# A change to a kernel

A Trainium2 kernel in raw Bass. Each change is traced through the code before it is run; then its result is given, and at the end why.

## The inputs

The reference program's inputs, by name, type and shape:

~~~text
x: float32 [4096, 128]
adj: float32 [4096, 4096]
L0_gnn_kernel: float32 [128, 128]
L0_gnn_bias: float32 [128]
L0_gnn_beta: float32 [4096]
L1_gnn_H_v: float32 [128, 1]
L2_gnn_W: float32 [128, 256]
L2_gnn_b: float32 [128]
L3_gnn_Wq: float32 [128, 128]
L3_gnn_bq: float32 [128]
L3_gnn_Wk: float32 [128, 128]
L3_gnn_bk: float32 [128]
L3_gnn_Wv: float32 [128, 128]
L3_gnn_bv: float32 [128]
L3_gnn_Ws: float32 [128, 128]
L3_gnn_bs: float32 [128]
L3_gnn_Wb: float32 [384, 1]
~~~

## The kernel

This version passes the check below. Parts that the changes do not touch are left out, as marked.

~~~python
from contextlib import ExitStack
import numpy as np
import concourse.bass as bass
from concourse import mybir
F32 = mybir.dt.float32
BF16 = mybir.dt.bfloat16
I32 = mybir.dt.int32
ALU = mybir.AluOpType
ACT = mybir.ActivationFunctionType
AX = mybir.AxisListType
P = 128
N = 4096
T = N // P
NB = 8
BW = N // NB
TB = BW // P
NQ = 4
MQ = T // NQ
H = 4
C = P // H
NC = N // P
QC = 4
QW = QC * P
NP = N // QW
QUADS = T * NP
NBUF = 3
STEPS = -(-QUADS // NBUF)
BEHIND = NBUF + 1
ZERO_ROW = NB * P * T * TB
EPS = 1e-5
NEG = -1e30
FLOOR = 1.5e38
SCALE = float(np.float32(1.0) / np.float32(np.sqrt(C)))
def build(nc, x, adj_rows, k0, b0, beta, hv, w2, b2, wq, bq, wkvs, bkvs, wb, out, h1_table, h2_table, kv_table, adj_table):
    ctx = ExitStack()
    with ctx:
        def sb(name, shape, dt=F32):
            return ctx.enter_context(nc.sbuf_tensor(name, shape, dt))
        def sem(name):
            return ctx.enter_context(nc.semaphore(name))
        x_sb = sb("x_sb", [P, T, P])
        h_sb = sb("h_sb", [P, T, P])
        stats = sb("stats", [P, T, 6])
# ... lines 44 to 50 left out
        w2_sb = sb("w2_sb", [P, 2, P])
# ... lines 52 to 58 left out
        wb_bc = sb("wb_bc", [P, 3 * P])
        hv_bc = sb("hv_bc", [P, P])
        hmask = sb("hmask", [P, H])
        h_t = sb("h_t", [P, 2, P + 1])
        hT = sb("hT", [P, 2, P])
        aggT = sb("aggT", [P, BW])
        tiny = sb("tiny", [P, 1])
        work = sb("work", [P, 31240])
        tri = sb("tri", [P, P], BF16)
        ones_b = sb("ones_b", [P, P], BF16)
# ... lines 69 to 91 left out
        steps = sb("steps", [P, 1])
        stepsi = sb("stepsi", [P, 1], I32)
        qnum = sb("qnum", [P, 3])
        qnum1 = sb("qnum1", [P, 3])
        qcmp = sb("qcmp", [P, 3, T])
        qval = sb("qval", [P, 4, 3])
        qdiag = sb("qdiag", [P, 3, P])
        quad_col = sb("quad_col", [P, 3 * P], I32)
        quad_tile = sb("quad_tile", [P, 3 * P], I32)
        quad_last = sb("quad_last", [P, 3 * P], I32)
        quad_first = sb("quad_first", [P, 3 * P])
        cap = sb("cap", [P, 3 * P])
        idxf = sb("idxf", [P, 2, NC])
# ... lines 105 to 109 left out
        upd = work[:, 22528:23040].rearrange("p (t f) -> p t f", t=TB)
# ... lines 111 to 122 left out
        e1 = e[:, :, 0, :]
        eT = work[:, 12800:14848].rearrange("p (c h n) -> p c h n", c=QC, h=H)
        kT = work[:, 14848:15360]
        acc, outT, o, dif, fin, hmean, sm, aggS = (work[:, 15360 + P * n:15360 + P * n + P] for n in range(8))
        qz = work[:, 16384:17920].rearrange("p (b h n) -> p b h n", b=NBUF, h=H)
        junk = work[:, 24576:24704]
        kvrow = work[:, 24704:25216].rearrange("p (b f) -> p b f", b=2)
        qT = work[:, 20480:24576]
        xr = h_sb
        ps = ctx.enter_context(nc.psum_tensor("ps", [P, 8, 512], F32))
        ld = sem("ld")
# ... lines 134 to 143 left out
        link_q = sem("link_q")
# ... lines 145 to 158 left out
        link_e = {k: sem(f"link_e{k}") for k in (1, 2, 3)}
        state_reset = {k: sem(f"state_reset{k}") for k in (1, 2, 3)}
# ... lines 161 to 164 left out
        e_ready = {k: sem(f"e_ready{k}") for k in (1, 3)}
# ... lines 166 to 170 left out
        pv_read = {k: sem(f"pv_read{k}") for k in (1, 2, 3)}
        w_done = sem("w_done")
        w_read = sem("w_read")
        agg_ready = sem("agg_ready")
        qz_ready = sem("qz_ready")
        kT_done = sem("kT_done")
        kT_out = sem("kT_out")
        agT_done = sem("agT_done")
# ... lines 179 to 183 left out
        z_ready = sem("z_ready")
        ez_ready = sem("ez_ready")
# ... lines 186 to 215 left out
        link_u = sem("link_u")
        ht_copied = sem("ht_copied")
        NLD = 16
# ... lines 219 to 222 left out
        def settle(eng):
            eng.nop(nofuse=True)
# ... lines 225 to 233 left out
            def ahead(self, n):
                turn = self.turn + (self.b + n) // NBUF if (self.b + n) // NBUF else self.turn
                return Quad(turn, (self.b + n) % NBUF)
        def each_quad(eng, body):
            last = eng.value_load(stepsi[0:1, 0:1], min_val=1, max_val=STEPS)
            with eng.Fori(0, last) as i:
                for b in range(NBUF):
                    body(Quad(i, b))
            return last
        def adj_loaded(eng, k, g):
            eng.wait_ge(ac_full[k][g.b], 16 * (g.turn + 1))
        def nodes_gathered(eng, k, g):
            eng.wait_ge(hg_full[k][g.b], 16 * QC * (g.turn + 1))
        def quad_value(eng, table, q, most):
            return eng.value_load(table[0:1, bass.ds(q, 1)], min_val=0, max_val=most)
# ... lines 249 to 257 left out
            def end(self):
                assert self.n == self.per, self.n
        @block.sync
        def _(sp):
# ... lines 262 to 315 left out
            store_rows(1)
            sp.wait_ge(tables_ready, 1)
            sp.wait_ge(ag_all, 1)
            load_adj(1)
            store_rows(2)
            load_adj(2)
            store_rows(3)
            load_adj(3)
            with sp.Fori(0, 4) as i:
                sp.wait_ge(state_reset[3], 8 * i + 10)
                sp.dma_start(out[bass.ds(i * (N // 4), N // 4), :].rearrange("(t p) f -> p t f", p=P),
                             x_sb[:, bass.ds(8 * i, 8), :]).then_inc(fin_out, 16)
            sp.wait_ge(fin_out, 64)
        @block.gpsimd
        def _(pool):
            for s in primed:
                pool.sem_inc(s, 1)
            nc.gpsimd.iota(iota_s[:, :, :], [[1, P], [0, T]], 0, 0, True).then_inc(iotas, 1)
            nc.gpsimd.iota(iota_c[:, :, :], [[1, NC], [0, T]], 0, 0, True).then_inc(iotas, 1)
            nc.gpsimd.iota(iota_m[:, :], [[1, T]], 0, 0, True).then_inc(iotas, 1)
# ... lines 336 to 420 left out
        def _(act):
            def normalise(k):
                act.wait_ge(var_ready[k], 1)
                nc.scalar.activation(lnw[:, 3, :], lnw[:, 2, :], ACT.Sqrt).then_inc(std_ready[k], 1)
                act.wait_ge(ln_ready[k], 1)
                def relu(t, b):
                    if k in (0, 2, 3):
                        wait(act, tr_done[k], t - 1)
                    if k == 0:
                        wait(act, ht_copied, t - 1)
                    if k == 1:
                        wait(act, mean_done, t - 1)
                    if k in (1, 2) and not isinstance(t, int):
                        act.wait_ge(row_stored[k][b], 8 * (t - b))
                    nc.scalar.activation(h_t[:, b, 0:P], x_sb[:, t, :], ACT.Relu, bias=nmean[:, bass.ds(t, 1)],
                                         scale=rstd[:, bass.ds(t, 1)]).then_inc(ht_ready[k], 1)
                each_tile(act, relu)
            def use_exp():
                nc.scalar.activation(tiny[:, 0:1], ones[:, 0:1], ACT.Exp)
# ... lines 440 to 454 left out
            def turned1(g):
                act.wait_ge(eT_done[1], g.q + 2)
                act.wait_ge(pv_done[1], g.q + 2)
                nc.scalar.activation(eT[:, :, 0, :], ps[:, 3, :].rearrange("p (c n) -> p c n", c=QC),
                                     ACT.Copy).then_inc(eT_out[1], 1)
            def step1(g):
                turned1(g)
                exps1(g.ahead(1))
            use_exp()
            act.wait_ge(tables_ready, 1)
            exps1(Quad(0, 0))
            each_quad(act, step1)
            normalise(2)
            normalise(3)
            def keys(g):
                q, b = g.q, g.b
                act.wait_ge(kT_done, q + 2)
                act.wait_ge(s_done, H * q + 1)
                nc.scalar.activation(kT[:, :], ps[:, 0, :], ACT.Copy).then_inc(kT_out, 1)
            grown3, nbest3, alpha3, part3 = (sm[:, 12 * n + 12:12 * n + 24].rearrange("p (b h) -> p b h", b=NBUF)
                                             for n in range(1, 5))
# ... lines 476 to 483 left out
            def step3(g):
                q = g.q
                keys(g.ahead(1))
                for c in (0, 2):
                    act.wait_ge(eT_done[3], QC * q + c + 2)
                    act.wait_ge(pv_done[3], q + 2)
                    nc.scalar.activation(eT[:, c, :, :], ps[:, 5, :].rearrange("p (h n) -> p h n", h=H),
                                         ACT.Copy).then_inc(eT_out[3], 1)
                exps3(g.ahead(1))
                act.wait_ge(pv_done[3], q + 3)
                act.wait_ge(o_done, q + 1)
                nc.scalar.activation(outT[:, :], ps[:, 7, 0:P], ACT.Copy).then_inc(oT_out, 1)
                with act.If(quad_value(act, quad_last, q, 1) == 1):
                    act.wait_ge(z_ready, quad_value(act, quad_tile, q, T - 1) + 1)
                    nc.scalar.activation(sm[:, 87:88], sm[:, 86:87], ACT.Exp, scale=-1.0).then_inc(ez_ready, 1)
            use_exp()
            keys(Quad(0, 0))
            exps3(Quad(0, 0))
            each_quad(act, step3)
        @block.vector
        def _(dve):
            dve.wait_ge(ld, 16 * NLD)
            dve.wait_ge(cst, 7)
# ... lines 507 to 611 left out
                                               ALU.add).then_inc(list_read, 1)
                link.end()
            def number_quads():
                link = Link(dve, link_q, 20)
                ends_in = ends[:, 1:T + 1].rearrange("p (a t) -> p a t", a=1).to_broadcast([P, 3, T])
                nums = qnum[:, :].rearrange("p (c a) -> p c a", a=1).to_broadcast([P, 3, T])
                tile, begin, col, last = (qval[:, n, :] for n in range(4))
                link(nc.vector.tensor_tensor(qcmp[:, :, :], ends_in, nums, ALU.is_le))
                link(nc.vector.tensor_reduce(tile, qcmp[:, :, :], AX.X, ALU.add))
                link(nc.vector.tensor_tensor(qcmp[:, :, :], ends_in, qcmp[:, :, :], ALU.mult))
                link(nc.vector.tensor_reduce(begin, qcmp[:, :, :], AX.X, ALU.max))
                link(nc.vector.tensor_scalar(qnum1[:, :], qnum[:, :], 1.0, None, ALU.add))
                link(nc.vector.tensor_tensor(qcmp[:, :, :], ends_in, qnum1[:, :].rearrange("p (c a) -> p c a", a=1)
                                             .to_broadcast([P, 3, T]), ALU.is_equal))
                link(nc.vector.tensor_reduce(last, qcmp[:, :, :], AX.X, ALU.max))
                link(nc.vector.tensor_tensor(col, qnum[:, :], begin, ALU.subtract))
                link(nc.vector.tensor_scalar(col, col, float(QC), None, ALU.mult))
                link(nc.vector.scalar_tensor_tensor(col, tile, float(NC), col, ALU.mult, ALU.add))
                link(nc.vector.tensor_scalar(col, col, float(T * NC), None, ALU.min))
                link(nc.vector.tensor_scalar(tile, tile, float(T - 1), None, ALU.min))
                first = begin
                link(nc.vector.tensor_tensor(first, qnum[:, :], begin, ALU.is_equal))
                for n, (v, table) in enumerate(((col, quad_col), (tile, quad_tile), (last, quad_last),
                                                (first, quad_first))):
                    if n:
                        dve.wait_ge(qv_done, n)
                    for c in range(3):
                        ins = nc.vector.tensor_scalar(qdiag[:, c, :], ident[:, :], v[:, c:c + 1], None, ALU.mult)
                    ins.then_inc(qv_ready, 1)
                    dve.wait_ge(qv_done, n + 1)
                    link(nc.vector.tensor_copy(table[:, :], ps[:, 1, 0:3 * P]))
                link(nc.vector.tensor_scalar(cap[:, :], quad_first[:, :], -2.0 * FLOOR, FLOOR, ALU.mult, ALU.add))
                link(nc.vector.tensor_scalar(step_at[:, :], step_at[:, :], ends[:, T:T + 1], None, ALU.is_lt))
                link(nc.vector.tensor_reduce(steps[:, :], step_at[:, :], AX.X, ALU.add))
                link.end()
                nc.vector.tensor_copy(stepsi[:, :], steps[:, :]).then_inc(tables_ready, 1)
                dve.wait_ge(tables_ready, 1)
# ... lines 649 to 704 left out
            lists(NB - 1, 3)
            nc.vector.tensor_scalar(bounds[:, T + 1:T + 2], ends[:, T:T + 1], float(BEHIND), None, ALU.add).then_inc(bounds_ready, 1)
            dve.wait_ge(bounds_ready, 2)
            moments(1, NB)
            node_terms(1)
            number_quads()
            want, total = sm[:, 0:1], sm[:, 1:2]
            best, grown, nbest, alpha, part = (sm[:, 3 + NBUF * n:3 + NBUF * n + NBUF] for n in range(5))
            rden, some, none = (sm[:, 20 + n:21 + n] for n in range(3))
            def reset(k, turn):
                nc.vector.memset(acc, 0.0)
                nc.vector.memset(sm[:, 1:2] if k == 1 else sm[:, 4:8], 0.0).then_inc(state_reset[k], 1)
                dve.wait_ge(state_reset[k], turn + 2)
                settle(dve)
            def logits(g):
                q, b = g.q, g.b
                adj_loaded(dve, 1, g)
                nodes_gathered(dve, 1, g)
                dve.wait_ge(lgT_ready, q + 1)
                wait(dve, lg_done, q)
                link = Link(dve, link_a, 1, q)
                link(nc.vector.tensor_scalar(neg, ac[:, b, :, :].rearrange("p c n -> p (c n)"), 0.0, NEG,
                                             ALU.is_equal, ALU.mult))
                link.end()
                for c in range(QC):
                    ins = nc.vector.scalar_tensor_tensor(lgT[:, b, c, :], ac[:, b, c, :], hg1[:, b, c, P:P + 1],
                                                         neg[:, c * P:(c + 1) * P], ALU.mult, ALU.add)
                ins.then_inc(lgT_ready, 1)
            def maxima(g):
                q, b = g.q, g.b
                old = best[:, (b - 1) % NBUF:(b - 1) % NBUF + 1]
                capped = cap[:, bass.ds(q, 1)]
                dve.wait_ge(lg_done, q + 2)
                link = Link(dve, link_m[1], 2, q)
                link(nc.vector.tensor_reduce(want, ps[:, b, :], AX.X, ALU.max))
                link(nc.vector.scalar_tensor_tensor(best[:, b:b + 1], old, capped, want, ALU.min, ALU.max))
                link.end()
                nc.vector.scalar_tensor_tensor(grown[:, b:b + 1], old, capped, best[:, b:b + 1], ALU.min, ALU.subtract)
                nc.vector.tensor_scalar(nbest[:, b:b + 1], best[:, b:b + 1], -1.0, None, ALU.mult).then_inc(mx_ready[1], 1)
            def add_up(g):
                q, b = g.q, g.b
                dve.wait_ge(al_ready[1], q + 2)
                dve.wait_ge(e_ready[1], q + 3)
                nc.vector.scalar_tensor_tensor(total, total, alpha[:, b:b + 1], part[:, b:b + 1], ALU.mult, ALU.add)
                dve.wait_ge(pv_done[1], q + 3)
                nc.vector.scalar_tensor_tensor(acc, acc, alpha[:, b:b + 1], ps[:, 4 + b, 0:P], ALU.mult,
                                               ALU.add).then_inc(pv_read[1], 1)
                dve.wait_ge(pv_read[1], q + 3)
                settle(dve)
            def finish1(t, b):
                link = Link(dve, link_e[1], 7, t)
                link(nc.vector.reciprocal(rden, total))
                link(nc.vector.tensor_scalar(some, best[:, b:b + 1], 0.5 * NEG, None, ALU.is_gt))
                link(nc.vector.tensor_tensor(rden, rden, some, ALU.mult))
                link(nc.vector.tensor_scalar(none, some, -1.0, 1.0, ALU.mult, ALU.add))
                link(nc.vector.scalar_tensor_tensor(fin, acc, rden, x_sb[:, t, :], ALU.mult, ALU.add))
                link(nc.vector.scalar_tensor_tensor(o, hmean, none, fin, ALU.mult, ALU.add))
                nc.vector.bn_stats(stats[:, t, :], o)
                link(nc.vector.tensor_copy(x_sb[:, t, :], o))
                link.end()
                reset(1, t + 1)
            def step1(g):
                q, b = g.q, g.b
                logits(g.ahead(1))
                maxima(g.ahead(1))
                add_up(g)
                with dve.If(quad_value(dve, quad_last, q, 1) == 1):
                    finish1(quad_value(dve, quad_tile, q, T - 1), b)
            dve.wait_ge(mean_done, T + 1)
            nc.vector.tensor_scalar(hmean, ps[:, 6, 0:P], 1.0 / N, None, ALU.mult).then_inc(post_done[1], 1)
            dve.wait_ge(post_done[1], T + 1)
            nc.vector.memset(best[:, NBUF - 1:NBUF], 0.0)
            reset(1, 0)
            logits(Quad(0, 0))
            maxima(Quad(0, 0))
            each_quad(dve, step1)
            dve.wait_ge(state_reset[1], T + 2)
            moments(2, None)
            node_terms(2)
            def step2(g):
                q, b = g.q, g.b
                dve.wait_ge(pv_done[2], q + 3)
                dve.wait_ge(state_reset[2], quad_value(dve, quad_tile, q, T - 1) + 2)
                nc.vector.tensor_tensor(acc, acc, ps[:, b, 0:P], ALU.add).then_inc(pv_read[2], 1)
                dve.wait_ge(pv_read[2], q + 3)
                settle(dve)
                with dve.If(quad_value(dve, quad_last, q, 1) == 1):
                    t = quad_value(dve, quad_tile, q, T - 1)
                    link = Link(dve, link_e[2], 2, t)
                    dve.wait_ge(w_done, t + 1)
                    nc.vector.tensor_copy(aggS, acc).then_inc(agg_ready, 1)
                    dve.wait_ge(agg_ready, t + 2)
                    nc.vector.memset(acc, 0.0).then_inc(state_reset[2], 1)
                    dve.wait_ge(w_done, t + 2)
                    link(nc.vector.tensor_tensor(fin, ps[:, 3, 0:P], selfterm[:, t, :], ALU.add))
                    link(nc.vector.scalar_tensor_tensor(o, fin, 0.0, x_sb[:, t, :], ALU.max, ALU.add))
                    nc.vector.bn_stats(stats[:, t, :], o)
                    link.end()
                    nc.vector.tensor_copy(x_sb[:, t, :], o).then_inc(w_read, 1)
            nc.vector.memset(acc, 0.0).then_inc(state_reset[2], 1)
            each_quad(dve, step2)
            dve.wait_ge(w_read, T + 1)
            moments(3, None)
            node_terms(3)
            total3 = sm[:, 4:8]
            best3, grown3, nbest3, alpha3, part3, want3 = (
                sm[:, 12 * n + 12:12 * n + 24].rearrange("p (b h) -> p b h", b=NBUF) for n in range(6))
            z = [sm[:, 84 + n:85 + n] for n in range(3)]
            ez, nb_, some3, rl = sm[:, 87:88], sm[:, 88:89], sm[:, 92:96], sm[:, 96:100]
            per_head = (lambda v: v.rearrange("p (h a) -> p h a", a=1).to_broadcast([P, H, C]))
            def queries(g):
                q, b = g.q, g.b
                t = 0 if isinstance(q, int) else quad_value(dve, quad_tile, q, T - 1)
                if not isinstance(q, int):
                    dve.wait_ge(s_done, H * q - 2 * H + 1)
                nc.vector.tensor_tensor(qz[:, b, :, :], qT[:, bass.ds(t * P, P)].rearrange("p (a n) -> p a n", a=1)
                                        .to_broadcast([P, H, P]), hmask[:, :].rearrange("p (h a) -> p h a", a=1)
                                        .to_broadcast([P, H, P]), ALU.mult).then_inc(qz_ready, 1)
            def mask3(g):
                dve.wait_ge(agT_done, g.q + 2)
                dve.wait_ge(s_read, H * g.q + 1)
                nc.vector.tensor_scalar(neg, ps[:, 1, :], 0.0, NEG, ALU.is_equal, ALU.mult).then_inc(neg_ready, 1)
                dve.wait_ge(neg_ready, g.q + 2)
            def scores(g, heads):
                q, b = g.q, g.b
                if not isinstance(q, int):
                    dve.wait_ge(eT_done[3], QC * q - QC + 1)
                for h in heads:
                    dve.wait_ge(s_done, H * q + h + 2)
                    settle(dve)
                    nc.vector.tensor_tensor_reduce(out=e[:, b, h, :], in0=ps[:, 2 + h % 3, :], in1=neg, scale=1.0,
                                                   scalar=-3.0e38, op0=ALU.add, op1=ALU.max,
                                                   accum_out=want3[:, b, h:h + 1]).then_inc(s_read, 1)
            def maxima3(g):
# ... lines 839 to 845 left out
                nc.vector.scalar_tensor_tensor(grown3[:, b, :], old, capped, best3[:, b, :], ALU.min, ALU.subtract)
                nc.vector.tensor_scalar(nbest3[:, b, :], best3[:, b, :], -SCALE, None, ALU.mult).then_inc(mx_ready[3], 1)
            def turned3(g, c):
                dve.wait_ge(eT_done[3], QC * g.q + c + 2)
                dve.wait_ge(pv_done[3], g.q + 2)
                nc.vector.tensor_copy(eT[:, c, :, :], ps[:, 6, :].rearrange("p (h n) -> p h n", h=H)).then_inc(eT_outd, 1)
            def add_up3(g):
                q, b = g.q, g.b
                link = Link(dve, link_u, 3, q)
                dve.wait_ge(al_ready[3], q + 2)
                dve.wait_ge(e_ready[3], H * q + H + 2)
                link(nc.vector.tensor_tensor(total3, total3, alpha3[:, b, :], ALU.mult))
                link(nc.vector.tensor_tensor(total3, total3, part3[:, b, :], ALU.add))
                heads = acc.rearrange("p (h c) -> p h c", h=H)
                link(nc.vector.tensor_tensor(heads, heads, per_head(alpha3[:, b, :]), ALU.mult))
                link.end()
                dve.wait_ge(o_done, q + 2)
                nc.vector.tensor_tensor(acc, acc, ps[:, 7, P:2 * P], ALU.add).then_inc(pv_read[3], 1)
                dve.wait_ge(pv_read[3], q + 3)
                settle(dve)
            def finish3(t, b):
                link = Link(dve, link_e[3], 13, t)
                link(nc.vector.reciprocal(rl, total3))
                link(nc.vector.tensor_scalar(some3, best3[:, b, :], 0.5 * NEG, None, ALU.is_gt))
                link(nc.vector.tensor_tensor(rl, rl, some3, ALU.mult))
                link(nc.vector.tensor_copy(fin, xr[:, t, :]))
                link(nc.vector.tensor_tensor(o.rearrange("p (c h) -> p h c", h=H), acc.rearrange("p (h c) -> p h c", h=H),
                                             per_head(rl), ALU.mult))
                link(nc.vector.tensor_tensor(dif, o, fin, ALU.subtract))
                for n, v in enumerate((o, fin, dif)):
                    ins = nc.vector.tensor_tensor_reduce(out=junk, in0=v, in1=wb_bc[:, n * P:(n + 1) * P],
                                                         scale=1.0, scalar=z[n - 1] if n else 0.0, op0=ALU.mult,
                                                         op1=ALU.add, accum_out=z[n])
                    if n < 2:
                        link(ins)
                ins.then_inc(z_ready, 1)
                dve.wait_ge(ez_ready, t + 1)
                link(nc.vector.tensor_scalar(ez, ez, -1.0, -1.0, ALU.mult, ALU.add))
                link(nc.vector.reciprocal(nb_, ez))
                link(nc.vector.scalar_tensor_tensor(junk, dif, nb_, o, ALU.mult, ALU.add))
                link(nc.vector.tensor_tensor(fin, junk, x_sb[:, t, :], ALU.add))
                link(nc.vector.tensor_copy(x_sb[:, t, :], fin))
                link.end()
                reset(3, t + 1)
            def step3(g):
                q, b = g.q, g.b
                mask3(g.ahead(1))
                scores(g.ahead(1), (0, 1))
                turned3(g, 1)
                scores(g.ahead(1), (2, 3))
                maxima3(g.ahead(1))
                turned3(g, 3)
                queries(g.ahead(2))
                add_up3(g)
                with dve.If(quad_value(dve, quad_last, q, 1) == 1):
                    finish3(quad_value(dve, quad_tile, q, T - 1), b)
            nc.vector.memset(best3[:, NBUF - 1, :], 0.0)
            reset(3, 0)
            queries(Quad(0, 0))
            mask3(Quad(0, 0))
            scores(Quad(0, 0), range(H))
            maxima3(Quad(0, 0))
            queries(Quad(0, 1))
            each_quad(dve, step3)
        @block.tensor
        def _(pe):
            mm = nc.tensor.matmul
# ... lines 913 to 984 left out
                a_list(NB - 1, j)
            project(1)
            mm(ps[:, 6, 0:P], zeros[:, :], ident[:, :], start=False, stop=True).then_inc(mean_done, 1)
            for n in range(4):
                pe.wait_ge(qv_ready, n + 1)
                if n:
                    pe.wait_ge(link_q, 13 + n)
                mm(ps[:, 1, 0:3 * P], ones[:, :], qdiag[:, :, :].rearrange("p c n -> p (c n)"), start=True,
                   stop=True).then_inc(qv_done, 1)
            pe.wait_ge(tables_ready, 1)
            def logits(g):
                q, b = g.q, g.b
                pe.wait_ge(lgT_ready, q + 2)
                pe.wait_ge(e_ready[1], q + 1)
                for c in range(QC):
                    ins = nc.tensor.transpose(ps[:, b, c * P:(c + 1) * P], lgT[:, b, c, :], ident[:, :])
                ins.then_inc(lg_done, 1)
            def step1(g):
                q, b = g.q, g.b
                logits(g.ahead(1))
                pe.wait_ge(e_ready[1], q + 3)
                pe.wait_ge(eT_out[1], q + 1)
                for c in range(QC):
                    ins = nc.tensor.transpose(ps[:, 3, c * P:(c + 1) * P], e1[:, b, c * P:(c + 1) * P], ident[:, :])
                ins.then_inc(eT_done[1], 1)
                pe.wait_ge(eT_out[1], q + 2)
                pe.wait_ge(pv_read[1], q + 1)
                nodes_gathered(pe, 1, g)
                for c in range(QC):
                    ins = mm(ps[:, 4 + b, 0:P], eT[:, c, 0, :], hg1[:, b, c, 0:P], start=(c == 0), stop=(c == QC - 1))
                ins.then_inc(pv_done[1], 1)
# ... lines 1016 to 1019 left out
            def neighbours(g):
                q, b = g.q, g.b
                adj_loaded(pe, 2, g)
                nodes_gathered(pe, 2, g)
                pe.wait_ge(pv_read[2], q + 1)
                for c in range(QC):
                    ins = mm(ps[:, b, 0:P], hg2[:, b, c, :], ac[:, b, c, :], start=(c == 0), stop=(c == QC - 1))
                ins.then_inc(pv_done[2], 1)
            def step2(g):
                q, b = g.q, g.b
                neighbours(g.ahead(1))
                with pe.If(quad_value(pe, quad_last, q, 1) == 1):
                    t = quad_value(pe, quad_tile, q, T - 1)
                    pe.wait_ge(agg_ready, t + 2)
                    pe.wait_ge(w_read, t + 1)
                    mm(ps[:, 3, 0:P], aggS, w2_sb[:, 1, :], start=True, stop=True).then_inc(w_done, 1)
            neighbours(Quad(0, 0))
            each_quad(pe, step2)
            project(3)
            pe.wait_ge(post_done[3], T)
            def turn_rows(g):
                q, b = g.q, g.b
# ... lines 1042 to 1051 left out
            def scores(g, heads):
                q, b = g.q, g.b
                pe.wait_ge(kT_out, q + 2)
                pe.wait_ge(qz_ready, q + 2)
                for h in heads:
                    pe.wait_ge(s_read, H * q + max(h - 2, 0) + 1)
                    mm(ps[:, 2 + h % 3, :], qz[:, b, h, :], kT[:, :], start=True, stop=True).then_inc(s_done, 1)
# ... lines 1059 to 1090 left out
def kernel(**inputs):
# ... lines 1092 to 1105 left out
    a = {n: nc.dram_tensor("in_" + n, v.shape, mybir.dt.from_np(v.dtype), kind="ExternalInput").ap()
         for n, v in arrays.items()}
    out = nc.dram_tensor("out_x", (N, P), F32, kind="ExternalOutput").ap()
    h1_table, h2_table, kv_table, adj_table = (
        nc.dram_tensor(n, shape, F32, kind="Internal").ap()
# ... lines 1111 to 1117 left out
~~~

## The check

Each version is built for the chip and then run in the instruction-level simulator with its race detector on. The run must end, and the outputs must be finite and agree with the reference within bounds. A version can fail by a data race, a semaphore race, a deadlock, NaN or inf, wrong values, a read of memory that it has not written, or a refusal by the build. The simulator fills memory that was never written with NaN and refuses most reads of bytes that still belong to an earlier tile. The race detector takes semaphore waits and drains, with what follows from them, as order. Queue order serves between TensorE's matmuls and transposes, except in the row-tile case below; on another engine it does not order a compute instruction's write after an earlier compute instruction's read, whatever the distance. It also counts as data races, when nothing orders them, two engines on one PSUM bank and 32-partition quadrant, reads included; two matmuls from different row tiles of one tiling mode into one bank and quadrant; and two Pool instructions in which different Q7 cores both read or both write the same 16 partitions, the cores being counted from each operand's start partition. A wait on an engine's compute instruction covers its earlier compute instructions. Most reads of SBUF or PSUM bytes last written under another tensor's name are refused, padding included.

## Change 1, to the kernel above

~~~diff
--- before.py
+++ after.py
@@ -27,6 +27,7 @@
 STEPS = -(-QUADS // NBUF)
 BEHIND = NBUF + 1
 ZERO_ROW = NB * P * T * TB
+FT = 8
 EPS = 1e-5
 NEG = -1e30
 FLOOR = 1.5e38
@@ -62,6 +63,11 @@
         h_t = sb("h_t", [P, 2, P + 1])
         hT = sb("hT", [P, 2, P])
         aggT = sb("aggT", [P, BW])
+        totals = {k: sb(f"totals{k}", [P, T + 1, n]) for k, n in ((1, 1), (3, H))}
+        tops = {k: sb(f"tops{k}", [P, T + 1, n]) for k, n in ((1, 1), (3, H))}
+        rden = sb("rden", [P, FT, H])
+        some = sb("some", [P, FT, H])
+        zed = sb("zed", [P, FT, 1])
         tiny = sb("tiny", [P, 1])
         work = sb("work", [P, 31240])
         tri = sb("tri", [P, P], BF16)
@@ -92,13 +98,11 @@
         steps = sb("steps", [P, 1])
         stepsi = sb("stepsi", [P, 1], I32)
         qnum = sb("qnum", [P, 3])
-        qnum1 = sb("qnum1", [P, 3])
         qcmp = sb("qcmp", [P, 3, T])
-        qval = sb("qval", [P, 4, 3])
+        qval = sb("qval", [P, 3, 3])
         qdiag = sb("qdiag", [P, 3, P])
         quad_col = sb("quad_col", [P, 3 * P], I32)
         quad_tile = sb("quad_tile", [P, 3 * P], I32)
-        quad_last = sb("quad_last", [P, 3 * P], I32)
         quad_first = sb("quad_first", [P, 3 * P])
         cap = sb("cap", [P, 3 * P])
         idxf = sb("idxf", [P, 2, NC])
@@ -123,11 +127,13 @@
         e1 = e[:, :, 0, :]
         eT = work[:, 12800:14848].rearrange("p (c h n) -> p c h n", c=QC, h=H)
         kT = work[:, 14848:15360]
-        acc, outT, o, dif, fin, hmean, sm, aggS = (work[:, 15360 + P * n:15360 + P * n + P] for n in range(8))
+        outT, hmean, sm = (work[:, 15360 + P * n:15360 + P * n + P] for n in range(3))
         qz = work[:, 16384:17920].rearrange("p (b h n) -> p b h n", b=NBUF, h=H)
-        junk = work[:, 24576:24704]
-        kvrow = work[:, 24704:25216].rearrange("p (b f) -> p b f", b=2)
-        qT = work[:, 20480:24576]
+        junk = work[:, 24704:24832]
+        kvrow = work[:, 24832:25344].rearrange("p (b f) -> p b f", b=2)
+        acc = work[:, 25344:29568].rearrange("p (t f) -> p t f", t=T + 1)
+        fin = work[:, 6656:10752].rearrange("p (v t f) -> p v t f", v=4, t=FT)
+        qT = work[:, 20480:24704]
         xr = h_sb
         ps = ctx.enter_context(nc.psum_tensor("ps", [P, 8, 512], F32))
         ld = sem("ld")
@@ -172,6 +178,8 @@
         w_done = sem("w_done")
         w_read = sem("w_read")
         agg_ready = sem("agg_ready")
+        summed2 = sem("summed2")
+        stat_done2 = sem("stat_done2")
         qz_ready = sem("qz_ready")
         kT_done = sem("kT_done")
         kT_out = sem("kT_out")
@@ -322,7 +330,7 @@
             store_rows(3)
             load_adj(3)
             with sp.Fori(0, 4) as i:
-                sp.wait_ge(state_reset[3], 8 * i + 10)
+                sp.wait_ge(link_e[3], 15 * i + 14)
                 sp.dma_start(out[bass.ds(i * (N // 4), N // 4), :].rearrange("(t p) f -> p t f", p=P),
                              x_sb[:, bass.ds(8 * i, 8), :]).then_inc(fin_out, 16)
             sp.wait_ge(fin_out, 64)
@@ -465,6 +473,12 @@
             exps1(Quad(0, 0))
             each_quad(act, step1)
             normalise(2)
+            act.wait_ge(summed2, 1)
+            with act.Fori(0, NB) as nb:
+                act.wait_ge(w_done, nb + 1)
+                settle(act)
+                nc.scalar.activation(aggT[:, :], acc[:, bass.ds(nb * TB, TB), :].rearrange("p t f -> p (t f)"),
+                                     ACT.Copy).then_inc(agg_ready, 1)
             normalise(3)
             def keys(g):
                 q, b = g.q, g.b
@@ -493,13 +507,13 @@
                 act.wait_ge(pv_done[3], q + 3)
                 act.wait_ge(o_done, q + 1)
                 nc.scalar.activation(outT[:, :], ps[:, 7, 0:P], ACT.Copy).then_inc(oT_out, 1)
-                with act.If(quad_value(act, quad_last, q, 1) == 1):
-                    act.wait_ge(z_ready, quad_value(act, quad_tile, q, T - 1) + 1)
-                    nc.scalar.activation(sm[:, 87:88], sm[:, 86:87], ACT.Exp, scale=-1.0).then_inc(ez_ready, 1)
             use_exp()
             keys(Quad(0, 0))
             exps3(Quad(0, 0))
             each_quad(act, step3)
+            with act.Fori(0, T // FT) as i:
+                act.wait_ge(z_ready, i + 1)
+                nc.scalar.activation(zed[:, :, :], zed[:, :, :], ACT.Exp, scale=-1.0).then_inc(ez_ready, 1)
         @block.vector
         def _(dve):
             dve.wait_ge(ld, 16 * NLD)
@@ -612,27 +626,22 @@
                                                ALU.add).then_inc(list_read, 1)
                 link.end()
             def number_quads():
-                link = Link(dve, link_q, 20)
+                link = Link(dve, link_q, 16)
                 ends_in = ends[:, 1:T + 1].rearrange("p (a t) -> p a t", a=1).to_broadcast([P, 3, T])
                 nums = qnum[:, :].rearrange("p (c a) -> p c a", a=1).to_broadcast([P, 3, T])
-                tile, begin, col, last = (qval[:, n, :] for n in range(4))
+                tile, begin, col = (qval[:, n, :] for n in range(3))
                 link(nc.vector.tensor_tensor(qcmp[:, :, :], ends_in, nums, ALU.is_le))
                 link(nc.vector.tensor_reduce(tile, qcmp[:, :, :], AX.X, ALU.add))
                 link(nc.vector.tensor_tensor(qcmp[:, :, :], ends_in, qcmp[:, :, :], ALU.mult))
                 link(nc.vector.tensor_reduce(begin, qcmp[:, :, :], AX.X, ALU.max))
-                link(nc.vector.tensor_scalar(qnum1[:, :], qnum[:, :], 1.0, None, ALU.add))
-                link(nc.vector.tensor_tensor(qcmp[:, :, :], ends_in, qnum1[:, :].rearrange("p (c a) -> p c a", a=1)
-                                             .to_broadcast([P, 3, T]), ALU.is_equal))
-                link(nc.vector.tensor_reduce(last, qcmp[:, :, :], AX.X, ALU.max))
                 link(nc.vector.tensor_tensor(col, qnum[:, :], begin, ALU.subtract))
                 link(nc.vector.tensor_scalar(col, col, float(QC), None, ALU.mult))
                 link(nc.vector.scalar_tensor_tensor(col, tile, float(NC), col, ALU.mult, ALU.add))
                 link(nc.vector.tensor_scalar(col, col, float(T * NC), None, ALU.min))
-                link(nc.vector.tensor_scalar(tile, tile, float(T - 1), None, ALU.min))
+                link(nc.vector.tensor_scalar(tile, tile, float(T), None, ALU.min))
                 first = begin
                 link(nc.vector.tensor_tensor(first, qnum[:, :], begin, ALU.is_equal))
-                for n, (v, table) in enumerate(((col, quad_col), (tile, quad_tile), (last, quad_last),
-                                                (first, quad_first))):
+                for n, (v, table) in enumerate(((col, quad_col), (tile, quad_tile), (first, quad_first))):
                     if n:
                         dve.wait_ge(qv_done, n)
                     for c in range(3):
@@ -708,14 +717,15 @@
             moments(1, NB)
             node_terms(1)
             number_quads()
-            want, total = sm[:, 0:1], sm[:, 1:2]
+            want = sm[:, 0:1]
             best, grown, nbest, alpha, part = (sm[:, 3 + NBUF * n:3 + NBUF * n + NBUF] for n in range(5))
-            rden, some, none = (sm[:, 20 + n:21 + n] for n in range(3))
-            def reset(k, turn):
+            def clear(k):
                 nc.vector.memset(acc, 0.0)
-                nc.vector.memset(sm[:, 1:2] if k == 1 else sm[:, 4:8], 0.0).then_inc(state_reset[k], 1)
-                dve.wait_ge(state_reset[k], turn + 2)
-                settle(dve)
+                if k != 2:
+                    nc.vector.memset(sm[:, 3:6] if k == 1 else sm[:, 12:24], 0.0)
+                    nc.vector.memset(totals[k][:, :, :], 0.0)
+                nc.vector.memset(tiny[:, 0:1], 0.0).then_inc(state_reset[k], 1)
+                dve.wait_ge(state_reset[k], 2)
             def logits(g):
                 q, b = g.q, g.b
                 adj_loaded(dve, 1, g)
@@ -743,78 +753,89 @@
                 nc.vector.tensor_scalar(nbest[:, b:b + 1], best[:, b:b + 1], -1.0, None, ALU.mult).then_inc(mx_ready[1], 1)
             def add_up(g):
                 q, b = g.q, g.b
+                t = quad_value(dve, quad_tile, q, T)
+                total = totals[1][:, bass.ds(t, 1), :].rearrange("p t a -> p (t a)")
                 dve.wait_ge(al_ready[1], q + 2)
                 dve.wait_ge(e_ready[1], q + 3)
+                settle(dve)
                 nc.vector.scalar_tensor_tensor(total, total, alpha[:, b:b + 1], part[:, b:b + 1], ALU.mult, ALU.add)
+                nc.vector.tensor_copy(tops[1][:, bass.ds(t, 1), :].rearrange("p t a -> p (t a)"), best[:, b:b + 1])
                 dve.wait_ge(pv_done[1], q + 3)
-                nc.vector.scalar_tensor_tensor(acc, acc, alpha[:, b:b + 1], ps[:, 4 + b, 0:P], ALU.mult,
+                settle(dve)
+                nc.vector.scalar_tensor_tensor(acc[:, t, :], acc[:, t, :], alpha[:, b:b + 1], ps[:, 4 + b, 0:P], ALU.mult,
                                                ALU.add).then_inc(pv_read[1], 1)
                 dve.wait_ge(pv_read[1], q + 3)
                 settle(dve)
-            def finish1(t, b):
-                link = Link(dve, link_e[1], 7, t)
-                link(nc.vector.reciprocal(rden, total))
-                link(nc.vector.tensor_scalar(some, best[:, b:b + 1], 0.5 * NEG, None, ALU.is_gt))
-                link(nc.vector.tensor_tensor(rden, rden, some, ALU.mult))
-                link(nc.vector.tensor_scalar(none, some, -1.0, 1.0, ALU.mult, ALU.add))
-                link(nc.vector.scalar_tensor_tensor(fin, acc, rden, x_sb[:, t, :], ALU.mult, ALU.add))
-                link(nc.vector.scalar_tensor_tensor(o, hmean, none, fin, ALU.mult, ALU.add))
-                nc.vector.bn_stats(stats[:, t, :], o)
-                link(nc.vector.tensor_copy(x_sb[:, t, :], o))
+            def wide(v, f=P):
+                return v.to_broadcast([P, FT, f])
+            def finish1(i):
+                link = Link(dve, link_e[1], 8, i)
+                tiles = bass.ds(FT * i, FT)
+                r, one = rden[:, :, 0:1], some[:, :, 0:1]
+                xs = x_sb[:, tiles, :]
+                link(nc.vector.reciprocal(r, totals[1][:, tiles, :]))
+                link(nc.vector.tensor_scalar(one, tops[1][:, tiles, :], 0.5 * NEG, None, ALU.is_gt))
+                link(nc.vector.tensor_tensor(r, r, one, ALU.mult))
+                link(nc.vector.tensor_scalar(one, one, -1.0, 1.0, ALU.mult, ALU.add))
+                nc.vector.tensor_tensor(fin[:, 0, :, :], acc[:, tiles, :], wide(r), ALU.mult)
+                link(nc.vector.tensor_tensor(fin[:, 1, :, :], hmean.rearrange("p (a f) -> p a f", a=1)
+                                             .to_broadcast([P, FT, P]), wide(one), ALU.mult))
+                link(nc.vector.tensor_tensor(fin[:, 0, :, :], fin[:, 0, :, :], fin[:, 1, :, :], ALU.add))
+                link(nc.vector.tensor_tensor(xs, fin[:, 0, :, :], xs, ALU.add))
+                for j in range(FT):
+                    ins = nc.vector.bn_stats(stats[:, FT * i + j, :], x_sb[:, FT * i + j, :])
+                link(ins)
                 link.end()
-                reset(1, t + 1)
             def step1(g):
-                q, b = g.q, g.b
                 logits(g.ahead(1))
                 maxima(g.ahead(1))
                 add_up(g)
-                with dve.If(quad_value(dve, quad_last, q, 1) == 1):
-                    finish1(quad_value(dve, quad_tile, q, T - 1), b)
             dve.wait_ge(mean_done, T + 1)
             nc.vector.tensor_scalar(hmean, ps[:, 6, 0:P], 1.0 / N, None, ALU.mult).then_inc(post_done[1], 1)
             dve.wait_ge(post_done[1], T + 1)
-            nc.vector.memset(best[:, NBUF - 1:NBUF], 0.0)
-            reset(1, 0)
+            clear(1)
             logits(Quad(0, 0))
             maxima(Quad(0, 0))
-            each_quad(dve, step1)
-            dve.wait_ge(state_reset[1], T + 2)
+            end = Quad(each_quad(dve, step1), 0)
+            dve.wait_ge(e_ready[1], end.q + 3)
+            settle(dve)
+            with dve.Fori(0, T // FT) as i:
+                finish1(i)
             moments(2, None)
             node_terms(2)
             def step2(g):
                 q, b = g.q, g.b
+                t = quad_value(dve, quad_tile, q, T)
                 dve.wait_ge(pv_done[2], q + 3)
-                dve.wait_ge(state_reset[2], quad_value(dve, quad_tile, q, T - 1) + 2)
-                nc.vector.tensor_tensor(acc, acc, ps[:, b, 0:P], ALU.add).then_inc(pv_read[2], 1)
+                settle(dve)
+                nc.vector.tensor_tensor(acc[:, t, :], acc[:, t, :], ps[:, b, 0:P], ALU.add).then_inc(pv_read[2], 1)
                 dve.wait_ge(pv_read[2], q + 3)
                 settle(dve)
-                with dve.If(quad_value(dve, quad_last, q, 1) == 1):
-                    t = quad_value(dve, quad_tile, q, T - 1)
-                    link = Link(dve, link_e[2], 2, t)
-                    dve.wait_ge(w_done, t + 1)
-                    nc.vector.tensor_copy(aggS, acc).then_inc(agg_ready, 1)
-                    dve.wait_ge(agg_ready, t + 2)
-                    nc.vector.memset(acc, 0.0).then_inc(state_reset[2], 1)
-                    dve.wait_ge(w_done, t + 2)
-                    link(nc.vector.tensor_tensor(fin, ps[:, 3, 0:P], selfterm[:, t, :], ALU.add))
-                    link(nc.vector.scalar_tensor_tensor(o, fin, 0.0, x_sb[:, t, :], ALU.max, ALU.add))
-                    nc.vector.bn_stats(stats[:, t, :], o)
-                    link.end()
-                    nc.vector.tensor_copy(x_sb[:, t, :], o).then_inc(w_read, 1)
-            nc.vector.memset(acc, 0.0).then_inc(state_reset[2], 1)
+            clear(2)
             each_quad(dve, step2)
-            dve.wait_ge(w_read, T + 1)
+            dve.sem_inc(summed2, 1)
+            with dve.Fori(0, NB) as nb:
+                link = Link(dve, link_e[2], 1, nb)
+                xs = x_sb[:, bass.ds(nb * TB, TB), :]
+                dve.wait_ge(w_done, nb + 2)
+                nc.vector.tensor_tensor(upd, ps[:, 3, :].rearrange("p (t f) -> p t f", t=TB),
+                                        selfterm[:, bass.ds(nb * TB, TB), :], ALU.add).then_inc(w_read, 1)
+                dve.wait_ge(w_read, nb + 2)
+                settle(dve)
+                link(nc.vector.scalar_tensor_tensor(xs, upd, 0.0, xs, ALU.max, ALU.add))
+                link.end()
+                for j in range(TB):
+                    ins = nc.vector.bn_stats(stats[:, nb * TB + j, :], x_sb[:, nb * TB + j, :])
+                ins.then_inc(stat_done2, 1)
+            dve.wait_ge(stat_done2, NB)
             moments(3, None)
             node_terms(3)
-            total3 = sm[:, 4:8]
             best3, grown3, nbest3, alpha3, part3, want3 = (
                 sm[:, 12 * n + 12:12 * n + 24].rearrange("p (b h) -> p b h", b=NBUF) for n in range(6))
-            z = [sm[:, 84 + n:85 + n] for n in range(3)]
-            ez, nb_, some3, rl = sm[:, 87:88], sm[:, 88:89], sm[:, 92:96], sm[:, 96:100]
             per_head = (lambda v: v.rearrange("p (h a) -> p h a", a=1).to_broadcast([P, H, C]))
             def queries(g):
                 q, b = g.q, g.b
-                t = 0 if isinstance(q, int) else quad_value(dve, quad_tile, q, T - 1)
+                t = 0 if isinstance(q, int) and q == 0 else quad_value(dve, quad_tile, q, T)
                 if not isinstance(q, int):
                     dve.wait_ge(s_done, H * q - 2 * H + 1)
                 nc.vector.tensor_tensor(qz[:, b, :, :], qT[:, bass.ds(t * P, P)].rearrange("p (a n) -> p a n", a=1)
@@ -851,44 +872,54 @@
                 nc.vector.tensor_copy(eT[:, c, :, :], ps[:, 6, :].rearrange("p (h n) -> p h n", h=H)).then_inc(eT_outd, 1)
             def add_up3(g):
                 q, b = g.q, g.b
-                link = Link(dve, link_u, 3, q)
+                t = quad_value(dve, quad_tile, q, T)
+                total = totals[3][:, bass.ds(t, 1), :].rearrange("p t h -> p (t h)")
+                link = Link(dve, link_u, 2, q)
                 dve.wait_ge(al_ready[3], q + 2)
                 dve.wait_ge(e_ready[3], H * q + H + 2)
-                link(nc.vector.tensor_tensor(total3, total3, alpha3[:, b, :], ALU.mult))
-                link(nc.vector.tensor_tensor(total3, total3, part3[:, b, :], ALU.add))
-                heads = acc.rearrange("p (h c) -> p h c", h=H)
-                link(nc.vector.tensor_tensor(heads, heads, per_head(alpha3[:, b, :]), ALU.mult))
+                settle(dve)
+                nc.vector.tensor_copy(tops[3][:, bass.ds(t, 1), :].rearrange("p t h -> p (t h)"), best3[:, b, :])
+                heads = acc[:, t, :].rearrange("p (h c) -> p h c", h=H)
+                nc.vector.tensor_tensor(heads, heads, per_head(alpha3[:, b, :]), ALU.mult)
+                link(nc.vector.tensor_tensor(total, total, alpha3[:, b, :], ALU.mult))
+                link(nc.vector.tensor_tensor(total, total, part3[:, b, :], ALU.add))
                 link.end()
                 dve.wait_ge(o_done, q + 2)
-                nc.vector.tensor_tensor(acc, acc, ps[:, 7, P:2 * P], ALU.add).then_inc(pv_read[3], 1)
+                settle(dve)
+                nc.vector.tensor_tensor(acc[:, t, :], acc[:, t, :], ps[:, 7, P:2 * P], ALU.add).then_inc(pv_read[3], 1)
                 dve.wait_ge(pv_read[3], q + 3)
                 settle(dve)
-            def finish3(t, b):
-                link = Link(dve, link_e[3], 13, t)
-                link(nc.vector.reciprocal(rl, total3))
-                link(nc.vector.tensor_scalar(some3, best3[:, b, :], 0.5 * NEG, None, ALU.is_gt))
-                link(nc.vector.tensor_tensor(rl, rl, some3, ALU.mult))
-                link(nc.vector.tensor_copy(fin, xr[:, t, :]))
-                link(nc.vector.tensor_tensor(o.rearrange("p (c h) -> p h c", h=H), acc.rearrange("p (h c) -> p h c", h=H),
-                                             per_head(rl), ALU.mult))
-                link(nc.vector.tensor_tensor(dif, o, fin, ALU.subtract))
-                for n, v in enumerate((o, fin, dif)):
-                    ins = nc.vector.tensor_tensor_reduce(out=junk, in0=v, in1=wb_bc[:, n * P:(n + 1) * P],
-                                                         scale=1.0, scalar=z[n - 1] if n else 0.0, op0=ALU.mult,
-                                                         op1=ALU.add, accum_out=z[n])
-                    if n < 2:
-                        link(ins)
-                ins.then_inc(z_ready, 1)
-                dve.wait_ge(ez_ready, t + 1)
-                link(nc.vector.tensor_scalar(ez, ez, -1.0, -1.0, ALU.mult, ALU.add))
-                link(nc.vector.reciprocal(nb_, ez))
-                link(nc.vector.scalar_tensor_tensor(junk, dif, nb_, o, ALU.mult, ALU.add))
-                link(nc.vector.tensor_tensor(fin, junk, x_sb[:, t, :], ALU.add))
-                link(nc.vector.tensor_copy(x_sb[:, t, :], fin))
+            def finish3(i):
+                link = Link(dve, link_e[3], 15, i)
+                tiles = bass.ds(FT * i, FT)
+                o, dif, prod, more_prod = (fin[:, n, :, :] for n in range(4))
+                own = xr[:, tiles, :]
+                wide_wb = [wb_bc[:, n * P:(n + 1) * P].rearrange("p (a f) -> p a f", a=1).to_broadcast([P, FT, P])
+                           for n in range(3)]
+                link(nc.vector.reciprocal(rden[:, :, :], totals[3][:, tiles, :]))
+                link(nc.vector.tensor_scalar(some[:, :, :], tops[3][:, tiles, :], 0.5 * NEG, None, ALU.is_gt))
+                link(nc.vector.tensor_tensor(rden[:, :, :], rden[:, :, :], some[:, :, :], ALU.mult))
+                link(nc.vector.tensor_tensor(o.rearrange("p t (c h) -> p t h c", h=H),
+                                             acc[:, tiles, :].rearrange("p t (h c) -> p t h c", h=H),
+                                             rden[:, :, :].rearrange("p t (h a) -> p t h a", a=1)
+                                             .to_broadcast([P, FT, H, C]), ALU.mult))
+                link(nc.vector.tensor_tensor(dif, o, own, ALU.subtract))
+                nc.vector.tensor_tensor(prod, o, wide_wb[0], ALU.mult)
+                link(nc.vector.tensor_tensor(more_prod, own, wide_wb[1], ALU.mult))
+                link(nc.vector.tensor_tensor(prod, prod, more_prod, ALU.add))
+                link(nc.vector.tensor_tensor(more_prod, dif, wide_wb[2], ALU.mult))
+                link(nc.vector.tensor_tensor(prod, prod, more_prod, ALU.add))
+                nc.vector.tensor_reduce(zed[:, :, 0:1].rearrange("p t a -> p (t a)"), prod, AX.X, ALU.add).then_inc(z_ready, 1)
+                dve.wait_ge(ez_ready, i + 1)
+                settle(dve)
+                link(nc.vector.tensor_scalar(zed[:, :, :], zed[:, :, :], -1.0, -1.0, ALU.mult, ALU.add))
+                link(nc.vector.reciprocal(zed[:, :, :], zed[:, :, :]))
+                link(nc.vector.tensor_tensor(dif, dif, wide(zed[:, :, :]), ALU.mult))
+                link(nc.vector.tensor_tensor(o, o, dif, ALU.add))
+                link(nc.vector.tensor_tensor(x_sb[:, tiles, :], o, x_sb[:, tiles, :], ALU.add))
+                link(nc.vector.tensor_copy(tiny[:, 0:1], zed[:, 0, :]))
                 link.end()
-                reset(3, t + 1)
             def step3(g):
-                q, b = g.q, g.b
                 mask3(g.ahead(1))
                 scores(g.ahead(1), (0, 1))
                 turned3(g, 1)
@@ -897,16 +928,18 @@
                 turned3(g, 3)
                 queries(g.ahead(2))
                 add_up3(g)
-                with dve.If(quad_value(dve, quad_last, q, 1) == 1):
-                    finish3(quad_value(dve, quad_tile, q, T - 1), b)
-            nc.vector.memset(best3[:, NBUF - 1, :], 0.0)
-            reset(3, 0)
+            clear(3)
+            nc.vector.memset(qT[:, T * P:(T + 1) * P], 0.0)
             queries(Quad(0, 0))
             mask3(Quad(0, 0))
             scores(Quad(0, 0), range(H))
             maxima3(Quad(0, 0))
             queries(Quad(0, 1))
-            each_quad(dve, step3)
+            end = Quad(each_quad(dve, step3), 0)
+            dve.wait_ge(e_ready[3], H * end.q + H + 2)
+            settle(dve)
+            with dve.Fori(0, T // FT) as i:
+                finish3(i)
         @block.tensor
         def _(pe):
             mm = nc.tensor.matmul
@@ -985,10 +1018,10 @@
                 a_list(NB - 1, j)
             project(1)
             mm(ps[:, 6, 0:P], zeros[:, :], ident[:, :], start=False, stop=True).then_inc(mean_done, 1)
-            for n in range(4):
+            for n in range(3):
                 pe.wait_ge(qv_ready, n + 1)
                 if n:
-                    pe.wait_ge(link_q, 13 + n)
+                    pe.wait_ge(link_q, 10 + n)
                 mm(ps[:, 1, 0:3 * P], ones[:, :], qdiag[:, :, :].rearrange("p c n -> p (c n)"), start=True,
                    stop=True).then_inc(qv_done, 1)
             pe.wait_ge(tables_ready, 1)
@@ -1001,12 +1034,12 @@
                 ins.then_inc(lg_done, 1)
             def step1(g):
                 q, b = g.q, g.b
-                logits(g.ahead(1))
                 pe.wait_ge(e_ready[1], q + 3)
                 pe.wait_ge(eT_out[1], q + 1)
                 for c in range(QC):
                     ins = nc.tensor.transpose(ps[:, 3, c * P:(c + 1) * P], e1[:, b, c * P:(c + 1) * P], ident[:, :])
                 ins.then_inc(eT_done[1], 1)
+                logits(g.ahead(1))
                 pe.wait_ge(eT_out[1], q + 2)
                 pe.wait_ge(pv_read[1], q + 1)
                 nodes_gathered(pe, 1, g)
@@ -1026,15 +1059,15 @@
                     ins = mm(ps[:, b, 0:P], hg2[:, b, c, :], ac[:, b, c, :], start=(c == 0), stop=(c == QC - 1))
                 ins.then_inc(pv_done[2], 1)
             def step2(g):
-                q, b = g.q, g.b
                 neighbours(g.ahead(1))
-                with pe.If(quad_value(pe, quad_last, q, 1) == 1):
-                    t = quad_value(pe, quad_tile, q, T - 1)
-                    pe.wait_ge(agg_ready, t + 2)
-                    pe.wait_ge(w_read, t + 1)
-                    mm(ps[:, 3, 0:P], aggS, w2_sb[:, 1, :], start=True, stop=True).then_inc(w_done, 1)
             neighbours(Quad(0, 0))
             each_quad(pe, step2)
+            with pe.Fori(0, NB) as nb:
+                pe.wait_ge(agg_ready, nb + 2)
+                pe.wait_ge(w_read, nb + 1)
+                for j in range(TB):
+                    ins = mm(ps[:, 3, j * P:(j + 1) * P], aggT[:, j * P:(j + 1) * P], w2_sb[:, 1, :], start=True, stop=True)
+                ins.then_inc(w_done, 1)
             project(3)
             pe.wait_ge(post_done[3], T)
             def turn_rows(g):
~~~

### Trace

1. The diff, in order.
- FT = 8 is added.
- New SBUF tensors: `totals`, `tops`, `rden`, `some`, `zed`. `qnum1` and `quad_last` go, and `qval` shrinks to three rows.
- `work` views: `acc` becomes 33 tiles at 25344:29568, `fin` is 6656:10752, `qT` is 20480:24704, and `junk` and `kvrow` move up by 128.
- Semaphores `summed2` and `stat_done2` are new. SP now waits on `link_e[3]`.
- ACT gains an `aggT` loop and a `zed` Exp loop, and loses the per-tile `If`.
- DVE: `number_quads` has 16 links and the tile value caps at T. `reset` becomes `clear(k)`, which also writes `tiny`. The finish work runs in loops after the quads.
- PE: three table matmuls, `logits` moved later in `step1`, and an NB loop on bank 3.

2. View sizes. `acc`: 33*128 = 4224, and 25344+4224 = 29568, below 31240. `qT`: 20480+4224 = 24704, where `junk` starts. `junk` ends at 24832, and `kvrow` takes 512 columns up to 25344. `fin`: 4*8*128 = 4096, which ends at 10752. These printed views do not collide. `upd` at 22528:23040 lies inside `qT`, but phase 2 uses it before phase 3 fills `qT`. Views on the left-out lines (`ac`, `hg1`, `selfterm`) cannot be placed, so overlaps with `acc` or `fin` are not judged.

3. SBUF growth. `totals` and `tops` add 2*(33+132)*4 = 1320 bytes, and `rden`, `some` and `zed` add 288. About 1.5 KiB for `quad_last` goes, so the growth is small and no total is formed.

4. Does `link_q` still count right? Links before the loop: is_le, reduce, mult, reduce, subtract, mult, stt, min, min, first = 10. The old list had 13 and PE waited for 13+n. Copy n is now link 10+n, and PE waits for `10 + n`. Total: 10+3+3 = 16, the declared figure. `qv_done` runs 1, 2, 3 for three tables. The counts agree.

5. `quad_tile` can now be T = 32. `acc[:, 32, :]`, `totals[k][:, 32]`, `tops[k][:, 32]` and `qT` columns 4096:4224 all exist. `clear` writes `acc` and `totals`, and `nc.vector.memset(qT[:, T * P:(T + 1) * P], 0.0)` fills the last query tile before the quads. Its first reader is a later `queries` with t = 32, which comes after DVE waits such as `neg_ready`. No stray index is found.

6. Does the PE `step1` reorder make a cycle? Quad 0: `exps1(Quad(0,0))` needs the DVE prologue's `maxima`, which needs the first `logits`. That first call would sit on lines 1016 to 1019, left out. PE then transposes e1 and runs `logits` of quad 1, while ACT's `turned1(0)` waits for `eT_done`, given before those logits. DVE's maxima of quad 1 waits `lg_done` 3, given after them. ACT's exps of quad 1 then release PE's quad 1. A middle quad q repeats this with every count raised by q. The last trip only looks one quad ahead, as before. No engine waits on its own later work.

7. The phase 2 tail. `dve.sem_inc(summed2, 1)` comes after `dve.wait_ge(pv_read[2], q + 3)` of the last quad, so all `acc` writes are complete. ACT: `w_done` nb+1 (1 at nb=0, primed as the old `t + 1` shows), copy, `agg_ready` to nb+2. PE: `agg_ready` nb+2, `w_read` nb+1, four matmuls of 128 columns filling bank 3 (2 KiB), `w_done` to nb+2. DVE: wait nb+2, read bank 3, `w_read` to nb+2. At nb=7: 8, 9, 9. ACT rewrites `aggT` only after the previous block's matmuls. Each matmul has start=True and completes its own columns, so the clearing of has_written bits for the bank costs nothing. This handshake is sound.

8. `finish3` links: reciprocal, is_gt, mult, o, dif, more_prod, add, more_prod, add = 9; then scalar, reciprocal, dif, o, x_sb, tiny = 6. The total is 15, and `x_sb` is the 14th. SP waits `15 * i + 14`: 14, 29, 44, 59. With `link_e` unprimed, as `link_q` is shown to be, each wait meets the x_sb write of its own eight tiles. The closing `tiny` link is the 15th. Link's body is left out.

9. That points to `tiny`. Who else writes it? `use_exp` on ACT: `nc.scalar.activation(tiny[:, 0:1], ones[:, 0:1], ACT.Exp)`, with no increment. The new DVE write is `nc.vector.memset(tiny[:, 0:1], 0.0).then_inc(state_reset[k], 1)` in `clear(k)`. Both write column 0 on 128 partitions under one name.

10. Question for phase 1: is the ACT write before the memset? Before `clear(1)` DVE waits for `mean_done` T+1 and `post_done[1]` T+1. `mean_done` comes from PE's `project(1)` and the hmean matmul, which depend on ACT's relu outputs through `ht_ready[1]`. That covers ACT only up to its last relu. `use_exp()` stands immediately before ACT's wait on `tables_ready`, after the normalise work. The next ACT increments come from `exps1(Quad(0, 0))`, whose input `nbest` is signalled by `mx_ready[1]` in `maxima(Quad(0, 0))`, itself after `clear(1)`. DVE therefore has nothing to wait on that would cover `use_exp`.

11. Is the memset before the ACT write instead? `use_exp()` has no wait of its own on `state_reset`. The wait that follows it, `act.wait_ge(tables_ready, 1)`, is after the write, and `tables_ready` is given in `number_quads`, before `clear(1)` as well. Nor does any printed ACT line wait on `state_reset[1]`. The engines are separate instruction streams that synchronise only through semaphores, as the Trainium skill's architecture page states. The two writes are unordered both ways.

12. Could equal values excuse it? One writes exp(1) and the other 0; nobody needs the value, but a write against a write on the same bytes is still a race under the stated check. The old `reset` never touched `tiny`. Phase 3 repeats the pattern: ACT runs `use_exp()` after `normalise(3)`, and DVE runs `clear(3)` after `node_terms(3)`. In phase 2, `clear(2)` comes after e_ready waits that cover the phase 1 `use_exp`, so that one is ordered.

13. Remaining places. ACT's Exp on `zed` waits `z_ready` i+1, and DVE waits `ez_ready` i+1 before touching `zed`; the next pass is ordered behind that. Per-block `tops` and `totals` use quad-end waits followed by `settle`. In `finish1`, `fin` is written after `e_ready[1]` end.q+3; whether look-ahead gathers land in 6656:10752 depends on left-out views.

14. Weighing. No deadlock, index or count fault appears in the printed lines. The `tiny` write-after-write between ACT and DVE in phase 1 holds on every schedule, comes before any later doubt, and only an unseen line could order it. The forecast is a data race, first at `clear(1)` against the first phase's `use_exp`.

Verdict before the run: it fails with a data race (chance of passing: 10 in 100).

### Result

The version failed with a data race.

~~~text
RaceCondition: Single-core race (core 0)
WRITE(tiny) without proper synchronization with prior op WRITE(tiny) which is Activation instruction #75, but this WRITE is only synchronized with Activation instructions through #74.
Prior Instruction I-1399 : ACT Activation out=[dt.float32@tiny_set:[[1, 128], [1, 1]]] in=[dt.float32@ones_set:[[128, 128], [1, 1]], 0, 1, 0] func=ActivationFunctionType.Exp 
Current Instruction I-2591 : DVE Memset out=[dt.float32@tiny_set:[[1, 128], [1, 1]]] mode=Const constant=0  update:S[state_reset1]++1
~~~

## Trying a fix

Steps 9 to 11 found it. `I-1399`, Activation #75, is the Exp of `use_exp`; `I-2591`, the memset of `tiny` updating `state_reset1`, is in `clear(1)`. DVE is covered only through #74. The increment can ride on DVE's own last memset, leaving `tiny` alone in all three clears.

~~~diff
--- before.py
+++ after.py
@@ -721,9 +721,9 @@
             best, grown, nbest, alpha, part = (sm[:, 3 + NBUF * n:3 + NBUF * n + NBUF] for n in range(5))
             def clear(k):
-                nc.vector.memset(acc, 0.0)
+                ins = nc.vector.memset(acc, 0.0)
                 if k != 2:
                     nc.vector.memset(sm[:, 3:6] if k == 1 else sm[:, 12:24], 0.0)
-                    nc.vector.memset(totals[k][:, :, :], 0.0)
-                nc.vector.memset(tiny[:, 0:1], 0.0).then_inc(state_reset[k], 1)
+                    ins = nc.vector.memset(totals[k][:, :, :], 0.0)
+                ins.then_inc(state_reset[k], 1)
                 dve.wait_ge(state_reset[k], 2)
             def logits(g):
~~~

`clear` still gives one increment, on its last memset: `totals` for phases 1 and 3, `acc` for phase 2. The wait for 2 therefore covers every clearing write, and no space changes. The `tiny` copy in `finish3` comes after DVE's wait on `ez_ready`, hence after both `use_exp` writes. What remains is a hidden fault, chiefly an overlap of `fin` or `acc` with views on left-out lines, or the phase 2 and 3 tails. Chance of passing: 66 in 100.

The patched version passed the check.

The pass confirms that nothing else printed needed the write to `tiny` in `clear`; the patched version was not run on a chip. The patch cures the fault: DVE no longer writes those bytes there, and it adds no wait and gives up no part of the change. The `tiny` copy in `finish3` stays. It is ordered through `ez_ready`, so it needs no mending, though it still borrows ACT's scratch.

## Why change 1 failed

The rule comes from the stated check and the message: two engines' writes to the same bytes need a semaphore path between them, whether or not anyone needs the value. Before the change these lines were protected because `reset` never wrote `tiny`. On a chip the order would be equally open, but no printed line reads `tiny`, so as far as the printed lines show either final value is harmless and only the checker objects (not run on a chip).

The trace in hindsight. The forecast was right. Steps 9 to 11 decided it, and they hold. The recounts hold too: 10+3+3 = 16 links on `link_q`, 15 links in `finish3` with the `x_sb` write 14th, and 4224 columns for `acc`. The result does not show the phase 3 repeat named in step 12; it rests partly on the left-out `node_terms`, and the patched version no longer has that write in `clear`. Steps 2, 6, 8 and 13 leaned on left-out lines. The patched version's pass settles for the check, not for a chip, the doubts on view overlaps and the PE reorder.

To carry over. When a change adds a write to a tensor, scratch included, list every other access to the same bytes, and check that each one is ordered before or after the new write, including an instruction on another engine that carries no increment.
